# A change to a kernel

A Trainium2 kernel in raw Bass. Each change is traced through the code before it is run; then its result is given, and at the end why.

## The inputs

From the reference program:

~~~python
kernel_name = 'mk_gnn_resnorm_d4_gnn_r8_44db38'
~~~

The reference program's inputs, by name, type and shape:

~~~text
x: float32 [6250, 128]
src: int32 [100000]
dst: int32 [100000]
edge_attr_128: float32 [100000, 128]
edge_type_3: int32 [100000]
edge_weight: float32 [100000]
L0_gnn_u: float32 [64, 128]
L0_gnn_W0: float32 [128, 384]
L0_gnn_b0: float32 [128]
L0_gnn_W1: float32 [128, 128]
L0_gnn_b1: float32 [128]
L0_gnn_W2: float32 [128, 128]
L0_gnn_b2: float32 [128]
L0_gnn_g0: float32 [128]
L0_gnn_bt0: float32 [128]
L0_gnn_g1: float32 [128]
L0_gnn_bt1: float32 [128]
L0_gnn_g2: float32 [128]
L0_gnn_bt2: float32 [128]
L1_gnn_W: float32 [128, 128]
L1_gnn_b: float32 [128]
L2_gnn_Wmsg: float32 [3, 256, 128]
L2_gnn_bmsg: float32 [3, 128]
L2_gnn_Wupd: float32 [256, 128]
L2_gnn_bupd: float32 [128]
L2_gnn_gamma: float32 [128]
L2_gnn_beta: float32 [128]
L3_gnn_W: float32 [128, 128]
L3_gnn_b: float32 [128]
L3_gnn_gamma: float32 [128]
L3_gnn_beta: float32 [128]
~~~

## The kernel

This version passes the check below. Parts that the changes do not touch are left out, as marked.

~~~python
from contextlib import ExitStack
import concourse.bass as bass
from concourse import mybir
ALU = mybir.AluOpType
ACT = mybir.ActivationFunctionType
AX_X = mybir.AxisListType.X
F32 = mybir.dt.float32
BF16 = mybir.dt.bfloat16
I32 = mybir.dt.int32
U32 = mybir.dt.uint32
DVE = mybir.EngineType.DVE
PE = mybir.EngineType.PE
SP = mybir.EngineType.SP
P = 128
N = 6250
E = 100000
D = 128
TYPES = 3
# ... lines 19 to 24 left out
CB = 7
ARING = 4
# ... lines 27 to 33 left out
HB = 14
# ... lines 35 to 38 left out
BLK = 4
BLK_SHIFT = 2
MAXB = (E + (BLK - 1) * GROUPS * GROUPS) // BLK
NBLK = MAXB + P
ZSPAN = 2048
TILES = 258
RING = 6
RR = TILES // RING
assert (MAXB + GROUPS * (P - 1)) // P <= TILES and RR * RING == TILES
assert NBLK - ZSPAN <= E // BLK
HALVES = 2 * RR
# ... lines 50 to 52 left out
MIXR = TILES // MIX
assert TILES == MIX * MIXR + RING
SPAN = {1: RING, 2: MIX, 3: RING}
TURNS = {1: RR, 2: MIXR + 1, 3: RR}
BEGUN = {1: 0, 2: RR, 3: RR + MIXR + 1}
# ... lines 58 to 62 left out
P_ONE, P_TYPE, P_W, P_DST, P_SRC, P_TO = 0, 1, 4, 5, 6, 7
ONE = D
ROW_A = D + PAY
ROW_G = D + 6
AW = D + 5
# ... lines 68 to 83 left out
class Chain:
    def __init__(self, eng, sem):
        self.eng, self.sem, self.n, self.at = eng, sem, 0, None
    def mark(self, ins):
        self.n += 1
        ins.then_inc(self.sem, 1)
        return self.n if self.at is None else self.at + (self.n - self.start)
    def last(self):
        return self.n if self.at is None else self.at + (self.n - self.start)
# ... lines 93 to 96 left out
    def enter(self, i, per):
        self.start, self.per, self.at = self.n, per, i * per + self.n
    def leave(self, turns):
        assert self.n - self.start == self.per, (self.n - self.start, self.per)
        self.n = self.start + self.per * turns
        self.at = None
def gnn_kernel(nc, x, src, dst, edge_attr, edge_type, edge_weight, u, W0, b0, W1, b1, W2, b2,
               g0, bt0, g1, bt1, g2, bt2, L1W, L1b, Wmsg, bmsg, Wupd, bupd, gam2, bet2,
               W3, b3, gam3, bet3, out):
    with ExitStack() as ctx:
        def sb(name, shape, dt=F32):
            return ctx.enter_context(nc.sbuf_tensor(name, shape, dt))
# ... lines 109 to 120 left out
        big = sb("big", [P, 2 * GROUPS * D + GROUPS * AW])
        pays_raw = sb("pays_raw", [P, TILES * BLK * PAY])
        ring_raw = sb("ring_raw", [P, ARING * CB * ROW_A])
        hot_raw = sb("hot_raw", [P, RING * BLK * P])
# ... lines 125 to 129 left out
        sums = sums_flat.rearrange("p (g w) -> p g w", w=AW)
# ... lines 131 to 142 left out
        def work(at, n):
            assert at + n <= GROUPS * AW
            return sums_flat[:, at:at + n], at + n
        hot1_f, at = work(0, 2 * GROUPS * HB)
        hot1 = hot1_f.bitcast(BF16).rearrange("p (s k g c) -> p s k g c", s=2, k=2, g=GROUPS)
        hot2_f, at = work(0, 2 * GROUPS * CB)
        hot2 = hot2_f.bitcast(BF16).rearrange("p (s k g c) -> p s k g c", s=2, k=2, g=GROUPS)
        src_hot_f, at = work(2 * GROUPS * HB, CB * P)
        src_hot = src_hot_f[0:GROUPS].bitcast(F16).rearrange("p (s n) -> p s n", s=2)
        next_f, at = work(at, GROUPS)
        next_rows = next_f[0:GROUPS]
        bases_f, at = work(at, 2 * 2 * GROUPS)
        bases = bases_f[0:GROUPS].bitcast(F16).rearrange("p (s k w) -> p s k w", s=2, k=2)
        counts_f, at = work(at, CB * GROUPS)
        counts = counts_f[0:GROUPS].bitcast(F16).rearrange("p (s n) -> p s n", s=2)
        prod_f, at = work(at, CB * 2 * GROUPS)
        prod = prod_f.rearrange("p (j k g) -> p j k g", j=CB, k=2)
        junk_f, at = work(at, CB * P // 2)
        junk = junk_f.bitcast(BF16).rearrange("p (j n) -> p j n", j=CB)
        src_bc_f, at = work(at, ARING * CB * P // 2)
# ... lines 163 to 168 left out
        slot_rows = ring_raw[:, 0:RING * BLK * ROW_A].rearrange("p (s w) -> p s w", s=RING)
        node_rows = ring_raw[:, 0:RING * BLK * ROW_G].rearrange("p (s w) -> p s w", s=RING)
# ... lines 171 to 174 left out
        hots = hot_raw[:, :].rearrange("p (s n) -> p s n", s=RING)
        hots3 = hot_raw[:, :].rearrange("p (s t n) -> p s t n", s=2, t=TYPES)
        own_shares = zr[:, 2:6, :].rearrange("p (t k) d -> p t k d", k=2)
        zeros = hot_raw[:, 0:BLK * BLK * ROW_A]
        lane_ids = sb("lane_ids", [P, P])
        ident = sb("ident", [P, P])
        ident_h = sb("ident_h", [P, P], BF16)
        before = sb("before", [P, P])
# ... lines 183 to 202 left out
        first_b = sb("first_b", [GROUPS, 2, GROUPS])
        heads = sb("heads", [GROUPS, 12])
        heads_i = sb("heads_i", [GROUPS, 2], I32)
        last_b = sb("last_b", [GROUPS, GROUPS + 1], U32)
        zero_idx = sb("zero_idx", [LASTP, LASTB], U32)
        key_bc = pays_raw[:, COLS * PAY:COLS * PAY + ARING * CB * P // 2].bitcast(I16).rearrange(
            "p (s n) -> p s n", s=ARING)
        rank = sb("rank", [P, 2, CB])
        found = sb("found", [P, 2, CB, 2])
        idx_edges = sb("idx_edges", [P, ARING, CB], U32)
        blk_i = sb("blk_i", [P, CB], I32)
        tile_on = B[0:GROUPS, 0:2 * TILES].rearrange("p (k t) -> p k t", k=2)
        tile_f = B[0:1, COLS:COLS + 2 * TILES].rearrange("p (k t) -> p k t", k=2)
        back = sb("back", [P, 2, TILES])
        at_blk = sb("at_blk", [1, 2, TILES], I32)
        at_sum = sb("at_sum", [1, 2, TILES], I32)
        at_x = sb("at_x", [1, TILES], I32)
        at_msg = sb("at_msg", [1, TILES], I32)
        local0 = B[:, 2 * COLS:2 * COLS + TILES]
        away = B[:, 3 * COLS:3 * COLS + 2 * TILES].rearrange("p (k t) -> p k t", k=2)
        to_blk = sb("to_blk", [P, TILES], U32)
        idx_blk = sb("idx_blk", [P, RING], U32)
# ... lines 225 to 231 stand in the diff
        rstd = sb("rstd", [P, GROUPS])
        nmr = sb("nmr", [P, GROUPS])
        rcnt = sb("rcnt", [P, GROUPS])
        ctype = sb("ctype", [P, TYPES, GROUPS])
        dinv = sb("dinv", [P, GROUPS])
        deg = sb("deg", [P, 3, GROUPS])
        wraw = zt[:, 0:6, :]
        wT = sb("wT", [P, 6, D])
        wcat = sb("wcat", [P, 8, D])
        w3 = sb("w3", [P, D])
        cols = sb("cols", [P, 13])
        bc_src = A[0:1, 0:VECTORS * D]
        bc = sb("bc", [P, VECTORS, D])
        bias0 = sb("bias0", [P, 1])
        bn_st = sb("bn_st", [P, NBN, 6])
        bn_mv = sb("bn_mv", [P, 2])
        bn_c = sb("bn_c", [P, 4, 4])
        ps = ctx.enter_context(nc.psum_tensor("ps", [P, 8, 512], F32))
        lanes_turned = ps[0:LCOLS, 6:8, :].rearrange("p b n -> p (b n)").bitcast(BF16)[:, 0:LTURNS * P].rearrange(
            "p (q n) -> p q n", q=LTURNS)
        lane_turn = zr[0:LCOLS, :, :].rearrange("p j d -> p (j d)")[:, 0:LTURNS * P // 2].bitcast(BF16).rearrange(
            "p (q n) -> p q n", q=LTURNS)
        lane_bc = [v[:, :, :].rearrange("p j d -> p (j d)")[:, 0:LANE_SETS * BLK * P // 2].bitcast(BF16).rearrange(
            "p (r n) -> p r n", r=LANE_SETS) for v in (zr, zt)]
        def bank(b, n=512):
            return ps[:, b, 0:n]
# ... lines 258 to 278 left out
        lanes_chain, lanes_ready = sem("lanes_chain"), sem("lanes_ready")
        rows_in = [sem(f"rows_in{r}") for r in range(RING)]
        kept, hot_ready, products, added = sem("kept"), sem("hot_ready"), sem("products"), sem("added")
        cols_ready, shown, src_hots, gathered, staged = (sem(s) for s in (
            "cols_ready", "shown", "src_hots", "gathered", "staged"))
# ... lines 284 to 307 left out
        def tslot(j, base=0):
            return ps[:, base + j // 4, (j % 4) * D:(j % 4 + 1) * D]
        def tslots(base=0):
            return banks(base, STEP * D)
# ... lines 312 to 339 left out
        def _(sp):
# ... lines 341 to 360 left out
            def load_keys(r, a):
                for to, v, n in ((key_bc, key_rows, P), (src_bc, src_rows, P // 2)):
                    sp.dma_start(to[0:n, a, :], v[bass.ds(r * CB, CB), :].rearrange("c n -> (c n)")[None, :].broadcast_to(
# ... lines 364 to 410 left out
            def load_tiles(q):
                table, rows, k = (slots, slot_rows, 0) if q == 0 else (gbuf, node_rows, 1)
                with sp.Fori(0, RR) as i:
                    at = loaded(at_blk, k, i, SP, MAXB)
                    for r in range(RING):
                        sp.wait_ge(products, i * RING + (q * TILES + r + 1))
                        if q < 2:
                            sp.wait_ge(kept, i * RING + (q * TILES + r + 1))
                        sp.dma_start(rows[:, r, :], table[bass.ds(at[r], P), :]).then_inc(rows_in[r], 16)
# ... lines 420 to 422 left out
            for layer in range(1, 4):
                if layer == 2:
# ... lines 425 to 431 left out
                    with sp.Fori(0, MIXR + 1) as i:
                        for r in range(RING):
                            sp.wait_ge(src_hots, i * RING + (TILES - RING + r + 1))
                            sp.sem_inc(issued, 1)
                            sp.dma_start(lane_bc[r // LANE_SETS][:, r % LANE_SETS, :],
                                         lane_rows[bass.ds(i * (MIX * BLK) + r * BLK, BLK), :].rearrange(
                                             "c n -> (c n)")[None, :].broadcast_to([P, BLK * P])).then_inc(rows_in[r], 16)
                    sp.wait_ge(fetched_sent, 16 * MIXR)
                for r in range(RING):
                    sp.wait_ge(sent[r], 16 * (BEGUN[layer] + TURNS[layer]))
                load_tiles(layer)
# ... lines 443 to 454 left out
        def _(pool):
# ... lines 456 to 459 left out
            for k, by in ((0, 64), (1, 1)):
                steps.mark(pool.iota(group_f[:, k, :, :], [[by, GROUPS], [0, HB]], base=0, channel_multiplier=0,
                                     allow_small_or_imprecise_dtypes=True))
            pool.iota(lane_ids[:, :], [[1, P]], base=1, channel_multiplier=0,
                      allow_small_or_imprecise_dtypes=True).then_inc(consts, 1)
            pool.iota(row64[:, :], [[0, 1]], base=0, channel_multiplier=64,
                      allow_small_or_imprecise_dtypes=True).then_inc(consts, 1)
            pool.iota(row128[:, :], [[0, 1]], base=0, channel_multiplier=-P,
                      allow_small_or_imprecise_dtypes=True).then_inc(consts, 1)
            pool.iota(row_t[:, :], [[P, TYPES]], base=1 - P, channel_multiplier=1,
                      allow_small_or_imprecise_dtypes=True).then_inc(consts, 1)
            pool.iota(tile_ids[:, :], [[1, TILES]], base=0, channel_multiplier=0,
# ... lines 472 to 476 left out
            pool.affine_select(out=before[:, :], in_=ones[:, :], pattern=[[1, P]], base=0,
                               channel_multiplier=-1, compare_op=ALU.is_gt, fill=0.0).then_inc(consts, 1)
            pool.affine_select(out=ident[:, :], in_=ones[:, :], pattern=[[-1, P]], base=0,
                               channel_multiplier=1, compare_op=ALU.is_equal, fill=0.0).then_inc(consts, 1)
# ... lines 481 to 485 left out
            for t in range(TYPES):
                pool.tensor_scalar(pay8[:, :, P_TYPE + t], type_i, float(t), None, ALU.is_equal).then_inc(pays_ready, 1)
            pool.tensor_copy(pay8[:, :, P_W], w_f).then_inc(pays_ready, 1)
            pool.tensor_scalar(pay8[:, :, P_DST], dst_i, 1.0, None, ALU.add).then_inc(pays_ready, 1)
            pool.tensor_scalar(pay8[:, :, P_SRC], src_i, 1.0, None, ALU.add).then_inc(pays_ready, 1)
# ... lines 491 to 497 left out
                    bounds_check=NBLK - 1, oob_is_err=False).then_inc(last_zero, 16)
            pool.wait_ge(last_zero, 16 * LASTB)
            pool.sem_inc(issued, 1)
            edges = slots.rearrange("b (k w) -> (b k) w", k=BLK)
            def scatter_edges(i, u, arrived, lanes=(P,) * CB):
                pool.wait_ge(staged_a, i * ARING + (u + 1))
                pool.sem_inc(issued, 1)
                pool.wait_ge(placed, i * ARING + (u + 1))
                pool.sem_inc(issued, 1)
                pool.wait_ge(edge_in[u], arrived)
                pool.sem_inc(issued, 1)
                for j, n in enumerate(lanes):
                    pool.indirect_dma_start(
                        edges, bass.IndirectOffsetOnAxis(idx_edges[0:n, u, j:j + 1], 0),
                        edge_rows[0:n, u, j, :], None).then_inc(scattered[u], 16)
            with pool.Fori(0, ROUNDS - 1) as i:
                for u in range(ARING):
                    scatter_edges(i, u, i * 16 + 16)
            for u in range(ARING - 1):
                scatter_edges(ROUNDS - 1, u, 16 * ROUNDS)
            scatter_edges(ROUNDS - 1, ARING - 1, 16 * ROUNDS + 16, (P,) * LEFT + (TAIL,))
            steps = Chain(pool, lanes_chain)
            key_s = pays_raw[:, :].rearrange("p (t k w) -> p t k w", k=BLK, w=PAY)
# ... lines 521 to 530 stand in the diff
            steps.link(pool.tensor_tensor(away[:, 0, :], away[:, 0, :], key_s[:, :, 0, P_TO], ALU.add))
            pool.tensor_copy(to_blk[:, :], away[:, 0, :]).then_inc(lanes_ready, 1)
            for t, by in ((0, -P), (2, P)):
                part = big[:, 2 * GROUPS * D - TILES * BLK:2 * GROUPS * D].rearrange("p (t k) -> p t k", k=BLK)
                steps.link(pool.tensor_scalar(part, key_s[:, :, :, P_TYPE + t], float(by), None, ALU.mult))
                steps.link(pool.tensor_tensor(lane_f, lane_f, part, ALU.add))
            steps.mark(pool.tensor_copy(fetch_list[:, :, BLK], away[:, 0, RING:MIX * MIXR:MIX]))
            far = key_s[:, RING:MIX * MIXR:MIX]
            steps.mark(pool.tensor_scalar(fetch_g, far[:, :, :, P_TYPE + 2], 2.0, None, ALU.mult))
            steps.link(pool.tensor_scalar(fetch_f, far[:, :, :, P_SRC], float(TYPES), -float(TYPES), ALU.mult, ALU.add))
            steps.link(pool.tensor_tensor(fetch_f, fetch_f, far[:, :, :, P_TYPE + 1], ALU.add))
            steps.link(pool.tensor_tensor(fetch_f, fetch_f, fetch_g, ALU.add))
# ... lines 543 to 549 stand in the diff
                    pool.sem_inc(issued, 1)
                    pool.indirect_dma_start(
                        gbuf, bass.IndirectOffsetOnAxis(idx_blk[:, r:r + 1], 0), node_rows[:, r, :], None,
                        bounds_check=NBLK - 1, oob_is_err=False).then_inc(sent[r], 16)
                def fetch_messages(i, k):
                    if k == 0:
                        pool.wait_ge(fetch_listed, i + 1)
                        pool.sem_inc(issued, 1)
                    pool.indirect_dma_start(
                        fetched_rows[:, k, 0:D], None, msg_rows,
                        bass.IndirectOffsetOnAxis(fetch_idx[:, k:k + 1], 0)).then_inc(fetched, 16)
                def scatter_fetched(i):
                    pool.wait_ge(fetched, i * (16 * BLK) + 16 * BLK)
                    pool.sem_inc(issued, 1)
                    pool.indirect_dma_start(
                        gbuf, bass.IndirectOffsetOnAxis(fetch_idx[:, BLK:BLK + 1], 0),
                        fetched_rows[:, :, :].rearrange("p k w -> p (k w)"), None,
                        bounds_check=NBLK - 1, oob_is_err=False).then_inc(fetched_sent, 16)
                if layer == 2:
                    pool.wait_ge(msgs_out, 16 * STEPS)
                    pool.sem_inc(issued, 1)
                    with pool.Fori(0, MIXR) as i:
                        for r in range(RING):
# ... lines 573 to 578 left out
                else:
                    with pool.Fori(0, RR) as i:
# ... lines 581 to 584 left out
            pool.wait_ge(gathered, RING * (1 + BEGUN[3]))
            pool.memset(sums_flat, 0.0).then_inc(sums_zero2, 1)
            def add_own(i, first, count=2):
# ... lines 588 to 591 left out
                pool.tensor_tensor(b, b, bc[:, 2 + TYPES:3 + TYPES, :].broadcast_to([P, count, D]), ALU.add)
# ... lines 593 to 598 left out
            for i in range(STEPS):
                t = Bt[:, i * STEP:(i + 1) * STEP, :]
                pool.wait_ge(b_normed, (i + 1) * STEP)
                pool.tensor_tensor(t, t, bc[:, 0:1, :].broadcast_to([P, STEP, D]), ALU.mult).then_inc(scaled_b, 1)
                pool.wait_ge(scaled_b, i + 1)
                pool.tensor_tensor(t, t, bc[:, 1:2, :].broadcast_to([P, STEP, D]), ALU.add).then_inc(
# ... lines 605 to 610 left out
        def _(act):
            act.sem_inc(staged, 3)
            act.sem_inc(kept, RING)
            def place_batch(i, u):
# ... lines 615 to 619 left out
                act.copy(counts[:, u % 2, :], counts_of(u % 2)).then_inc(counts_taken, 1)
                if not first_of(i):
                    act.wait_ge(scattered[u], i * (16 * CB))
                act.copy(edge_rows[:, u, :, D:D + P_TO], pay8[:, bass.ds(r * CB, CB), 0:P_TO]).then_inc(staged_a, 1)
            def turn_nodes(i, js):
                for j in js:
                    g = i * STEP + j
                    act.copy(zr[:, j, :], X[:, bass.ds(g, 1), :].rearrange("p a d -> p (a d)")).then_inc(
                        prep_in, 1)
                    act.wait_ge(xt_done, g + 1)
                    act.copy(A[:, bass.ds(g * D, D)], bank(7, D)).then_inc(xt_copied, 1)
            act.wait_ge(keys_t, 2)
            act.copy(src_t, turned_keys(0)).then_inc(src_t_out, 1)
# ... lines 633 to 637 left out
            for k in range(6):
                act.wait_ge(prep_t, k + 1)
                act.copy(wT[:, k, :], bank(7, D)).then_inc(prep_out, 1)
            for k in range(2):
                act.wait_ge(prep_t, 6 + k + 1)
                n = min(4, VECTORS - 4 * k)
                act.copy(bc[:, 4 * k:4 * k + n, :].rearrange("p k d -> p (k d)"), bank(7, n * D)).then_inc(
                    prep_out, 1)
            act.wait_ge(prep_t, 9)
            act.activation(bias0[:, :], ps[:, 7, 0:1], ACT.Identity, bias=cols[:, 1:2]).then_inc(prep_out, 1)
            act.wait_ge(x_in, 32)
            with act.Fori(2, 2 + STEPS) as i:
                for u in range(ARING):
                    place_batch(i, u)
                    turn_nodes(i - 2, range(2 * u, min(2 * u + 2, STEP)))
            with act.Fori(2 + STEPS, ROUNDS) as i:
                for u in range(ARING):
                    place_batch(i, u)
            def keep(q):
                with act.Fori(0, RR) as i:
                    for r in range(RING):
                        act.wait_ge(rows_in[r], i * 16 + (16 * RR * q + 16))
                        if q == 0:
                            act.copy(pays[:, bass.ds(i * RING + r, 1), :].rearrange("p a (k w) -> p (a k) w", k=BLK),
# ... lines 662 to 669 stand in the diff
                    for r in range(RING):
                        act.wait_ge(gathered, i * RING + (RING + base + r + 1))
                        if layer > 1 or not first_of(i):
# ... lines 673 to 679 stand in the diff
                                ins = act.activation(rows[:, j, 0:D], parts[:, j, :], ACT.Copy,
                                                     scale=pays_raw[:, bass.ds(at * (BLK * PAY) + (j * PAY + P_W), 1)])
                        else:
                            ins = act.copy(rows[:, :, 0:D], parts)
                        if layer == 1:
                            ins = act.copy(rows[:, :, D:ROW_G], pays[:, bass.ds(at, 1), :].rearrange(
                                "p a (k w) -> p (a k) w", k=BLK)[:, :, 0:ROW_G - D])
                        ins.then_inc(staged, 1)
                        if layer == 2 and r == 0 and mixed:
                            if not first_of(i):
                                act.wait_ge(fetched_sent, i * 16)
                            act.copy(fetch_idx[:, :], fetch_list[:, bass.ds(i, 1), :].rearrange(
                                "p a k -> p (a k)")).then_inc(fetch_listed, 1)
                if layer == 1:
                    act.wait_ge(turned_lanes, 1)
                    act.copy(lane_turn, lanes_turned).then_inc(lane_rows_made, 1)
                send_tiles(0)
                if layer == 2:
                    with act.Fori(1, 1 + STEPS) as i:
                        send_tiles(i)
                        normalise(X, i - 1, st["g2"]["z"], STEP, x_normed)
                with act.Fori(1 + STEPS if layer == 2 else 1, TURNS[layer] - (layer == 2)) as i:
                    send_tiles(i)
                if layer == 2:
                    send_tiles(MIXR, False)
            keep(0)
            def copy_t(stage, i):
                act.wait_ge(st[stage]["t"], i + 1)
                act.copy(zt_flat, tslots()).then_inc(st[stage]["c"], 1)
            def relu_cols(stage, i, bias):
                for h in range(2):
                    act.wait_ge(st[stage]["m"], i * 2 + (h + 1))
                    act.activation(A[:, bass.ds(i * (2 * HALF) + h * HALF, HALF)], bank(2 + h, HALF),
                                   ACT.Relu, bias=bias).then_inc(st[stage]["r"], 1)
            def bn_sqrt(k):
                act.wait_ge(bnsd_in, k + 1)
                act.activation(bn_c[:, k, 0:1], bn_mv[:, 1:2], ACT.Sqrt, bias=eps_col[:, :]).then_inc(
# ... lines 717 to 727 left out
            def affine_all(stage, k):
                def affine_cols(i):
                    for j in range(STEP):
                        act.activation(zr[:, j, :], A[:, bass.ds((i * STEP + j) * D, D)], ACT.Identity,
                                       bias=bn_c[:, k, 3:4], scale=bn_c[:, k, 2:3]).then_inc(st[stage]["z"], 1)
# ... lines 733 to 738 left out
            def ln_sqrt(k, i=None):
                part = slice(None) if i is None else bass.ds(i * STEP, STEP)
                act.wait_ge(mv_done, sum(MV_COUNT[:k - 1]) + 1 if i is None else i + (sum(MV_COUNT[:k - 1]) + 1))
                act.activation(sd[:, part], mv[:, 1, part], ACT.Sqrt,
                               bias=eps_col[:, :]).then_inc(sd_done, 1)
            def normalise(v, i, ready, count, done):
                act.wait_ge(ready, i * count + count)
                for j in range(STEP):
                    g = i * STEP + j
                    t = v[:, bass.ds(g, 1), :].rearrange("p a d -> p (a d)")
                    act.activation(t, t, ACT.Identity, bias=nmr[:, bass.ds(g, 1)],
# ... lines 750 to 755 left out
            def g2_copy(i):
# ... lines 757 to 759 left out
                act.copy(zt2[:, :, :].rearrange("p j d -> p (j d)"), tslots(4)).then_inc(st["g2"]["c"], 1)
            def g2_operands(i):
                act.wait_ge(f1_scaled, i + 1)
                for j in range(STEP):
                    g = i * STEP + j
                    act.activation(zr2[:, j, :], X[:, bass.ds(g, 1), :].rearrange("p a d -> p (a d)"),
                                   ACT.Identity, bias=nmr[:, bass.ds(g, 1)],
# ... lines 767 to 788 left out
            def own_in(i, first, count=2):
                if not first_of(i):
                    act.wait_ge(st["h2"]["t"], i)
                for k in range(count):
                    ins = act.copy(zr[:, k, :], X[:, bass.ds(first + k, 1), :].rearrange("p a d -> p (a d)"))
                ins.then_inc(st["h2"]["z"], 1)
            def own_t(i, count=2):
# ... lines 796 to 798 left out
                act.copy(zt_flat[:, 0:count * D], bank(4, count * D)).then_inc(st["h2"]["c"], 1)
            def own_scaled(i, first, count=2):
# ... lines 801 to 803 left out
                for k in range(count):
                    for t in range(TYPES):
                        to = At[:, bass.ds(first + k, 1), :].rearrange("p a d -> p (a d)") if t == 0 else own_shares[:, t - 1, k, :]
                        act.activation(to, ps[:, 5 + k, t * D:(t + 1) * D], ACT.Copy,
                                       scale=ctype[:, t, bass.ds(first + k, 1)])
                act.copy(Bt[:, bass.ds(first, count), :],
# ... lines 810 to 841 left out
            with act.Fori(0, STEPS) as i:
                for j in range(Z_CUT, STEP):
                    g = i * STEP + j
                    ins = act.activation(At[:, bass.ds(g, 1), :].rearrange("p a d -> p (a d)"),
                                         X[:, bass.ds(g, 1), :].rearrange("p a d -> p (a d)"), ACT.Identity,
                                         bias=small[:, 1, bass.ds(g, 1)], scale=small[:, 0, bass.ds(g, 1)])
# ... lines 848 to 865 left out
            with act.Fori(0, STEPS) as i:
                for j in range(Y_CUT, STEP):
                    g = i * STEP + j
                    t = X[:, bass.ds(g, 1), :].rearrange("p a d -> p (a d)")
                    act.activation(t, t, ACT.Identity, bias=nmr[:, bass.ds(g, 1)],
                                   scale=rstd[:, bass.ds(g, 1)]).then_inc(y_ready2, 1)
        @block.tensor
        def _(pe):
            pe.sem_inc(products, RING)
            pe.sem_inc(gathered, RING)
# ... lines 876 to 905 left out
            def count_batch(i, u):
                r, s = i * ARING + u, u % 2
                for j in range(CB):
                    ins = pe.matmul(counts_of(s)[:, j * GROUPS:].rearrange("p (n g) -> p n g", g=GROUPS),
                                    hot2[:, s, 0, :, j],
                                    hot2[:, s, 1, :, j][:, None, :].broadcast_to([P, CB - j, GROUPS]),
                                    start=j == 0, stop=j == CB - 1, skip_group_check=True)
                ins.then_inc(counted, 1)
            def look_up(u, j):
                s = u % 2
                to, hot = looked_up(s)[:, j, 0:2 * GROUPS], src_hot[:, s, j * P:(j + 1) * P]
                pe.matmul(to, hot, bases[:, s, 0, :], start=True, stop=False, skip_group_check=True)
                ins = pe.matmul(to, hot, bases[:, s, 1, :], start=False, stop=j == 0, skip_group_check=True)
                if j:
                    ins = pe.matmul(to[:, 0:GROUPS], hot, counts[:, s, (j - 1) * GROUPS:j * GROUPS], start=False,
# ... lines 921 to 942 left out
            for k in range(6):
                if k:
                    pe.wait_ge(prep_out, k)
                pe.transpose(bank(7, D), wraw[:, k, :], ident[:, :]).then_inc(prep_t, 1)
            pe.wait_ge(prep_out, 6)
            for k in range(2):
# ... lines 949 to 951 left out
                pe.matmul(bank(7, n), ones[0:1, :], bc_src[0:1, 4 * k * D:4 * k * D + n],
# ... lines 953 to 956 left out
            with pe.Fori(2, 2 + STEPS) as i:
                for u in range(ARING):
                    look_up_batch(i, u)
                    for j in range(2 * u, min(2 * u + 2, STEP)):
                        pe.wait_ge(prep_in, (i - 2) * STEP + (j + 1))
                        pe.transpose(bank(7, D), zr[:, j, :], ident[:, :]).then_inc(xt_done, 1)
# ... lines 963 to 970 left out
            for k, b in ((0, 5), (1, 1)):
                pe.matmul(bank(b, TILES), row128[0:GROUPS, 0:1].broadcast_to([GROUPS, P]), tile_on[:, k, :],
                          start=True, stop=True)
                pe.matmul(bank(b + 1, TILES), heads[:, 8 + k:9 + k].broadcast_to([GROUPS, P]), tile_on[:, k, :],
                          start=True, stop=True)
                pe.matmul(bank(b + 2, TILES), ones[0:GROUPS, :], tile_on[:, k, :],
                          start=True, stop=True).then_inc(tile_done, 1)
            def reduce(q):
                width = ONE + 1 if q == 0 else AW if q == 1 else D
                def one_round(i, beside=False):
                    for r in range(RING):
                        t = i * RING + r
                        rows = (slot_rows if q == 0 else node_rows)[:, r, :].rearrange("p (k w) -> p k w", k=BLK)
                        pe.wait_ge(hot_ready, t + (q * TILES + 1))
                        pe.wait_ge(added, t + (q * TILES + 1))
                        pe.wait_ge(rows_in[r], i * 16 + (16 * (RR * q + (MIXR + 1) * (q // 2)) + 16))
                        for j in range(BLK):
                            ins = pe.matmul(bank(r % 3, width), hots[:, r, j * P:(j + 1) * P], rows[:, j, 0:width],
                                            start=j == 0, stop=j == BLK - 1)
                        ins.then_inc(products, 1)
                        if beside and r == 0:
                            own_turn(i + 1)
                        if beside and r == RING // 2:
                            own_wide(i + 1)
                if q == 2:
                    with pe.Fori(0, OWN_SETS) as i:
                        one_round(i, True)
                with pe.Fori(OWN_SETS if q == 2 else 0, RR) as i:
                    one_round(i)
            def gather(layer):
                base = BEGUN[layer] * RING
                nodes = X[:, :, :].rearrange("p g d -> p (g d)") if layer == 1 else A
                def show_lanes(i, r):
                    h, k = r // (RING // 2), r % (RING // 2)
                    pe.wait_ge(cols_ready, i * 2 + ((layer // 2) * HALVES + h + 1))
                    for j in range(BLK):
                        ins = pe.matmul(bank(r % 3)[:, j * P:(j + 1) * P],
                                        lane_cols[:, h, k * BLK + j:k * BLK + j + 1].broadcast_to([P, P]),
                                        ident_h[:, :], start=True, stop=True)
                    ins.then_inc(shown, 1)
                def gather_tiles(i, ahead=RING):
                    at = loaded(at_msg if layer == 2 else at_x, None, i, PE, (GROUPS - 1) * D * (TYPES if layer == 2 else 1),
# ... lines 1013 to 1021 stand in the diff
                                                    msgs_flat[:, bass.ds(at[r] + t * D, D)],
                                                    start=t == 0, stop=t == TYPES - 1)
                            else:
                                ins = pe.matmul(to, hots[:, r, j * P:(j + 1) * P], nodes[:, bass.ds(at[r], D)],
                                                start=True, stop=True)
                        ins.then_inc(gathered, 1)
                        if layer != 2 and r < ahead:
                            show_lanes(i + (r + 3) // RING, (r + 3) % RING)
                if layer == 1:
                    pe.wait_ge(lanes_ready, 4)
                    for q in range(LTURNS):
                        ins = pe.transpose(lanes_turned[:, q, :], lanes_t[:, q * LCOLS:(q + 1) * LCOLS], ident_h[:, :])
                    ins.then_inc(turned_lanes, 1)
                if layer != 2:
                    for r in range(3):
                        show_lanes(0, r)
                with pe.Fori(0, TURNS[layer] - 1) as i:
                    gather_tiles(i)
                gather_tiles(TURNS[layer] - 1, RING - 3)
            def own_turn(i, count=2):
                pe.wait_ge(st["h2"]["z"], i + 1)
                if not first_of(i):
                    pe.wait_ge(st["h2"]["c"], i)
                for k in range(count):
                    ins = pe.transpose(bank(4, count * D)[:, k * D:(k + 1) * D], zr[:, k, :], ident[:, :])
                ins.then_inc(st["h2"]["t"], 1)
            def own_wide(i, count=2):
# ... lines 1049 to 1051 left out
                for k in range(count):
                    ins = pe.matmul(bank(5 + k), zt[:, k, :],
# ... lines 1054 to 1056 left out
            def turn(stage, i, operands=zr, base=0):
                for j in range(STEP):
                    pe.wait_ge(st[stage]["z"], i * STEP + (j + 1))
                    ins = pe.transpose(tslot(j, base), operands[:, j, :], ident[:, :])
                ins.then_inc(st[stage]["t"], 1)
            reduce(0)
            def mlp0(i):
                for h in range(2):
                    pe.matmul(bank(2 + h, HALF), wT[:, 0, :],
                              A[:, bass.ds(i * (2 * HALF) + h * HALF, HALF)], start=True, stop=False)
                    pe.matmul(bank(2 + h, HALF), wT[:, 1, :],
# ... lines 1068 to 1076 left out
            for k, stage in ((1, "mlp1"), (2, "mlp2")):
                def sublayer(i):
                    for h in range(2):
                        pe.matmul(bank(2 + h, HALF), wT[:, 2 + k, :],
# ... lines 1081 to 1103 left out
            def g2_wide(i):
                pe.wait_ge(st["g2"]["c"], i + 1)
                for j in range(STEP):
                    pe.wait_ge(st["g2"]["r"], i * STEP + (j + (2 if j == 0 else 1)))
                    pe.matmul(bank(6 + j % 2, TYPES * D), zt2[:, j, :],
# ... lines 1109 to 1153 left out
            def f3(i):
                for h in range(2):
                    pe.matmul(bank(2 + h, HALF), w3[:, :], zt_flat[:, h * HALF:(h + 1) * HALF],
# ... lines 1157 to 1169 left out
        def _(dve):
# ... lines 1171 to 1188 left out
            def hot_pairs(b, s):
                dve.tensor_tensor(hot1[:, s], sg[:, :, None, bass.ds(b * HB, HB)].broadcast_to([P, 2, GROUPS, HB]),
                                  group_e[:, :, :, :], ALU.is_equal).then_inc(hot1_ready, 1)
# ... lines 1192 to 1202 left out
            def ceil_shift(to, to_i, of, up, shift):
                link(dve.tensor_scalar(to, of, float(up), None, ALU.add))
                link(dve.tensor_copy(to_i, to))
                link(dve.tensor_scalar(to_i, to_i, shift, None, ALU.arith_shift_right))
                return dve.tensor_copy(to, to_i)
# ... lines 1208 to 1228 left out
            link(dve.tensor_scalar(blocks_f[:, 2, :], blocks_f[:, 0, :], 0.0, NOWHERE, ALU.is_equal, ALU.mult))
# ... lines 1230 to 1241 left out
            def show(i, u):
                r, s = i * ARING + u, u % 2
                dve.tensor_tensor(hot2[:, s], sg[:, :, None, bass.ds(r * CB, CB)].broadcast_to([P, 2, GROUPS, CB]),
                                  group_e[:, :, :, 0:CB], ALU.is_equal).then_inc(hot2_ready, 1)
                dve.wait_ge(key_in[u], i * 32 + 32)
                dve.tensor_scalar(src_hot[:, s, :], src_bc[0:GROUPS, u, :], row64[0:GROUPS, :], None, ALU.is_equal).then_inc(
# ... lines 1248 to 1250 left out
                for j in range(CB):
                    ins = dve.scalar_tensor_tensor(out=junk[:, j, :], in0=key_bc[:, u, j * P:(j + 1) * P], scalar=key_f[:, bass.ds(r * CB + j, 1)],
                                                   in1=before[:, :], op0=ALU.is_equal, op1=ALU.mult,
# ... lines 1254 to 1256 left out
            def next_bases(i, u):
                r, s = i * ARING + u, u % 2
                to = bases[:, 1 - s, :, 0:GROUPS]
# ... lines 1260 to 1265 left out
                dve.tensor_copy(to[:, 0, :], next_rows).then_inc(bases_steps, 1)
                dve.wait_ge(bases_steps, r * 2 + 2)
                dve.tensor_tensor(to[:, 1, :], next_rows, to[:, 0, :], ALU.subtract).then_inc(bases_ready, 1)
            def place(i, u):
                r, s = i * ARING + u, u % 2
                dve.wait_ge(looked, r + 1)
                dve.tensor_tensor(prod[:, :, :, :],
                                  looked_up(s)[:, :, 0:2 * GROUPS].rearrange("p j (k g) -> p j k g", k=2),
                                  hot2[:, s, 1].rearrange("p g j -> p j g")[:, :, None, :].broadcast_to(
# ... lines 1275 to 1289 left out
            def place_round(i, ahead=ARING):
                for u in range(ARING):
                    if u < ahead:
# ... lines 1293 to 1303 left out
                mark(dve.tensor_scalar(tile_on[:, k, :], tile_ids[:, :], heads[:, 6 + k:7 + k], None, ALU.is_ge))
            link(dve.tensor_scalar(tile_f[:, 0, :], tile_ids[0:1, :], float(P), -float(MAXB), ALU.mult, ALU.add))
            for k in range(2):
                link(dve.scalar_tensor_tensor(out=tile_on[:, k, :], in0=tile_ids[:, :], scalar=heads[:, 10 + k:11 + k],
                                              in1=tile_on[:, k, :], op0=ALU.is_lt, op1=ALU.mult))
            dve.sem_inc(tile_ready, 1)
            dve.wait_ge(looked, BATCHES)
            link(dve.memset(sums_flat, 0.0))
            for k, b in ((0, 5), (1, 1)):
                dve.wait_ge(tile_done, k + 1)
                mark(dve.tensor_copy(back[:, k, :], bank(b, TILES)))
                link(dve.tensor_tensor(tile_f[:, 1, :], tile_f[:, 0, :], ps[0:1, b + 2, 0:TILES], ALU.mult))
                link(dve.scalar_tensor_tensor(out=at_blk[:, k, :], in0=tile_f[:, 1, :], scalar=float(MAXB),
                                              in1=ps[0:1, b + 1, 0:TILES], op0=ALU.add, op1=ALU.add))
                mark(dve.tensor_scalar(at_sum[:, k, :], back[0:1, k, :], -AW / P, None, ALU.mult))
                if k == 0:
                    mark(dve.tensor_scalar(at_x[:, :], back[0:1, 0, :], -1.0, None, ALU.mult))
                    mark(dve.tensor_scalar(at_msg[:, :], back[0:1, 0, :], -float(TYPES), None, ALU.mult))
            wait(chain.last())
            dve.sem_inc(at_ready, 1)
            def reduce(q, sums_from=None):
                width = ONE + 1 if q == 0 else AW if q == 1 else D
                k = 0 if q == 0 else 1
# ... lines 1327 to 1358 stand in the diff
                half = RING // 2 * BLK
                def take_cols(i, h):
                    dve.tensor_copy(lane_cols[:, h, :], lanes[:, bass.ds(i * (2 * half) + h * half, half)]).then_inc(
                        cols_ready, 1)
                def one_hots(i, ahead=True):
                    for r in range(RING):
                        if layer == 2:
                            dve.wait_ge(rows_in[r], i * 16 + (16 * RR * 2 + 16))
                            dve.wait_ge(gathered, i * RING + (base + RING - 2 + r + 1))
                            for t in range(TYPES):
                                ins = dve.tensor_scalar(hots3[:, r % 2, t, :],
                                                        lane_bc[r // LANE_SETS][:, r % LANE_SETS, :], row_t[:, t:t + 1], None,
                                                        ALU.is_equal)
                        else:
                            dve.wait_ge(shown, i * RING + (layer // 2 * TILES + r + 1))
                            dve.wait_ge(gathered, i * RING + (base + r + 1))
                            ins = dve.tensor_scalar(hots[:, r, :], bank(r % 3), row_t[:, 1:2], None, ALU.is_equal)
                        ins.then_inc(src_hots, 1)
                        if layer != 2 and ahead and r % (RING // 2) == RING // 2 - 1:
                            take_cols(i + 1, r // (RING // 2))
                if layer != 2:
                    take_cols(0, 0)
                    take_cols(0, 1)
                with dve.Fori(0, TURNS[layer] - 1) as i:
                    one_hots(i)
                one_hots(TURNS[layer] - 1, False)
# ... lines 1385 to 1417 left out
            def normalised(to, v, g):
                return dve.tensor_scalar(to, tile(v, g), rstd[:, bass.ds(g, 1)], nmr[:, bass.ds(g, 1)],
# ... lines 1420 to 1470 left out
            dve.wait_ge(lanes_ready, 4)
# ... lines 1472 to 1474 left out
            link(dve.tensor_scalar(deg[:, 0, :], sums[:, :, AW - 1], 1.0, None, ALU.add))
# ... lines 1476 to 1488 left out
            def f1_results(i, messages=None, operands=None):
                dve.wait_ge(st["f1"]["m"], i + 1)
                link(dve.tensor_tensor(grouped(tslots(2)), grouped(tslots(2)),
                                       bc[:, 3 + TYPES:4 + TYPES, :].broadcast_to([P, STEP, D]), ALU.add))
# ... lines 1493 to 1503 left out
            def g2_results(i, js=range(STEP)):
                for j in js:
                    dve.wait_ge(st["g2"]["m"], i * STEP + (j + 1))
                    dve.tensor_tensor(tile(msgs, i * STEP + j), bank(6 + j % 2, TYPES * D),
# ... lines 1508 to 1535 left out
            dve.wait_ge(gathered, RING * (1 + BEGUN[3]))
# ... lines 1537 to 1560 left out
                chain.enter(i, 7)
                f2_results(i, i + 2)
                chain.leave(STEPS - 2)
            f2_results(STEPS - 2)
            f2_results(STEPS - 1)
            ln_count[0] += 1
            def add_gelu(i):
                dve.wait_ge(gelu_done, i + 1)
                link(dve.scalar_tensor_tensor(out=step_of(X, i), in0=step_of(X, i), scalar=2.0,
                                              in1=step_of(Bt, i), op0=ALU.mult, op1=ALU.add))
                group_stats(X, i)
            with dve.Fori(0, STEPS) as i:
                chain.enter(i, 1)
                add_gelu(i)
                chain.leave(STEPS)
            layer_norm_scale()
            mark(dve.tensor_tensor(small[:, 0, :], rstd[:, :], dinv[:, :], ALU.mult))
            link(dve.tensor_tensor(small[:, 1, :], nmr[:, :], dinv[:, :], ALU.mult))
            dve.sem_inc(z_scaled, 1)
            with dve.Fori(0, STEPS) as i:
                for j in range(Z_CUT):
                    g = i * STEP + j
                    ins = dve.tensor_scalar(tile(At, g), tile(X, g), small[:, 0, bass.ds(g, 1)],
# ... lines 1584 to 1589 stand in the diff
                    g = i * STEP + j
                    dve.scalar_tensor_tensor(out=zr[:, j, :], in0=tile(sums, g)[:, 0:D],
                                             scalar=dinv[:, bass.ds(g, 1)], in1=tile(At, g),
                                             op0=ALU.mult, op1=ALU.add).then_inc(st["f3"]["z"], 1)
            dve.wait_ge(loops_ready, GROUPS)
            blocks = 0
            for i in range(STEPS):
                if i:
                    dve.wait_ge(st["f3"]["t"], i)
                f3_operands(i)
                if i > 1:
                    dve.wait_ge(st["f3"]["r"], 2 * (i - 1))
                    while (blocks + 1) * BN_COLS <= (i - 1) * STEP * P:
                        column_stats(blocks)
                        blocks += 1
            batch_norm(3, "f3", blocks)[1].then_inc(bn_in, 1)
            dve.wait_ge(x_normed, 2 * GROUPS)
            add_to_nodes("x3")
            dve.sem_inc(y_scaled, 1)
            with dve.Fori(0, STEPS) as i:
                for j in range(Y_CUT):
                    g = i * STEP + j
                    normalised(tile(X, g), X, g).then_inc(y_ready, 1)
# ... lines 1613 to 1632 left out
~~~

## The check

Each version is built for the chip and then run in the instruction-level simulator with its race detector on. The run must end, and the outputs must be finite and agree with the reference within bounds. A version can fail by a data race, a semaphore race, a deadlock, NaN or inf, wrong values, a read of memory that it has not written, or a refusal by the build. The simulator fills memory that was never written with NaN and refuses most reads of bytes that still belong to an earlier tile. The race detector takes semaphore waits and drains, with what follows from them, as order. Queue order serves between TensorE's matmuls and transposes, except in the row-tile case below; on another engine it does not order a compute instruction's write after an earlier compute instruction's read, whatever the distance. It also counts as data races, when nothing orders them, two engines on one PSUM bank and 32-partition quadrant, reads included; two matmuls from different row tiles of one tiling mode into one bank and quadrant; and two Pool instructions in which different Q7 cores both read or both write the same 16 partitions, the cores being counted from each operand's start partition. A wait on an engine's compute instruction covers its earlier compute instructions. Most reads of SBUF or PSUM bytes last written under another tensor's name are refused, padding included.

## Change 1, to the kernel above

~~~diff
--- before.py
+++ after.py
@@ -225,7 +225,7 @@
         lanes = sb("lanes", [P, TILES * BLK], BF16)
         lanes_t = sb("lanes_t", [P, TILES * BLK], BF16)
         lane_cols = sb("lane_cols", [P, 2, RING // 2 * BLK], BF16)
-        dst_key = sb("dst_key", [P, TILES * BLK])
+        dst_lane = sb("dst_lane", [P, TILES * BLK])
         stats = sb("stats", [P, GROUPS, 6])
         mv = sb("mv", [P, 2, GROUPS])
         sd = sb("sd", [P, GROUPS])
@@ -521,10 +521,10 @@
             pool.wait_ge(kept, RING + TILES)
             pool.wait_ge(at_ready, 1)
             steps.mark(pool.tensor_tensor(local0[:, :], key_s[:, :, 0, P_SRC], back[:, 0, :], ALU.add))
-            lane_f = dst_key[:, :].rearrange("p (t k) -> p t k", k=BLK)
+            lane_f = dst_lane[:, :].rearrange("p (t k) -> p t k", k=BLK)
             steps.link(pool.tensor_tensor(lane_f, key_s[:, :, :, P_SRC],
                                           back[:, 0, :, None].broadcast_to([P, TILES, BLK]), ALU.add))
-            pool.tensor_copy(lanes[:, :], dst_key[:, :]).then_inc(lanes_ready, 1)
+            pool.tensor_copy(lanes[:, :], dst_lane[:, :]).then_inc(lanes_ready, 1)
             steps.mark(pool.tensor_scalar(away[:, 0, :], local0[:, :], 0.5, NOWHERE, ALU.is_lt, ALU.mult))
             steps.link(pool.tensor_scalar(away[:, 1, :], local0[:, :], P + 0.5, NOWHERE, ALU.is_gt, ALU.mult))
             steps.link(pool.tensor_tensor(away[:, 0, :], away[:, 0, :], away[:, 1, :], ALU.add))
@@ -543,7 +543,7 @@
             steps.link(pool.tensor_scalar(fetch_f, fetch_f, 0.0, None, ALU.max))
             pool.tensor_copy(fetch_list[:, :, 0:BLK], fetch_f).then_inc(lanes_ready, 1)
             pool.wait_ge(lanes_ready, 3)
-            pool.tensor_copy(lanes_t[:, :], dst_key[:, :]).then_inc(lanes_ready, 1)
+            pool.tensor_copy(lanes_t[:, :], dst_lane[:, :]).then_inc(lanes_ready, 1)
             def scatter_blocks(layer):
                 def scatter_block(i, r):
                     pool.wait_ge(staged, i * RING + (BEGUN[layer] * RING + 3 + r + 1))
@@ -662,8 +662,9 @@
                                      slot_rows[:, r, :].rearrange("p (k w) -> p k w", k=BLK)[:, :, D:ROW_A]).then_inc(
                                 kept, 1)
                         else:
-                            act.copy(dst_key[:, bass.ds(i * (RING * BLK) + r * BLK, BLK)],
-                                     node_rows[:, r, :].rearrange("p (k w) -> p k w", k=BLK)[:, :, AW]).then_inc(kept, 1)
+                            act.activation(dst_lane[:, bass.ds(i * (RING * BLK) + r * BLK, BLK)],
+                                           node_rows[:, r, :].rearrange("p (k w) -> p k w", k=BLK)[:, :, AW],
+                                           ACT.Identity, bias=back[:, 1, bass.ds(i * RING + r, 1)]).then_inc(kept, 1)
             def send(layer):
                 base = BEGUN[layer] * RING
                 def send_tiles(i, mixed=True):
@@ -673,7 +674,7 @@
                             act.wait_ge(sent[r], i * 16 + 16 * BEGUN[layer])
                         act.copy(idx_blk[:, r:r + 1], to_blk[:, bass.ds(i * SPAN[layer] + r, 1)])
                         rows = node_rows[:, r, :].rearrange("p (k w) -> p k w", k=BLK)
-                        parts = bank(3 + r % 3).rearrange("p (k d) -> p k d", k=BLK)
+                        parts = bank(r if layer == 2 else 3 + r % 3).rearrange("p (k d) -> p k d", k=BLK)
                         at = i * SPAN[layer] + r
                         if layer == 3:
                             for j in range(BLK):
@@ -1013,9 +1014,9 @@
                                 SPAN[layer])
                     for r in range(RING):
                         pe.wait_ge(src_hots, i * RING + (base + r + 1))
-                        pe.wait_ge(staged, i * RING + (base + r + 1))
+                        pe.wait_ge(staged, i * RING + (base + r + 1 - (3 if layer == 2 else 0)))
                         for j in range(BLK):
-                            to = bank(3 + r % 3)[:, j * P:(j + 1) * P]
+                            to = bank(r if layer == 2 else 3 + r % 3)[:, j * P:(j + 1) * P]
                             if layer == 2:
                                 for t in range(TYPES):
                                     ins = pe.matmul(to, hots3[:, r % 2, t, j * P:(j + 1) * P],
@@ -1327,32 +1328,41 @@
                 def one_hot(i, r):
                     dve.wait_ge(products, i * RING + (q * TILES + r + 1))
                     at = i * RING + r
-                    if q < 2:
-                        dve.wait_ge(rows_in[r], i * 16 + (16 * RR * q + 16))
-                        rows = (slot_rows if q == 0 else node_rows)[:, r, :].rearrange("p (k w) -> p k w", k=BLK)
-                        key = rows[:, :, (D + P_SRC if q == 0 else AW):][:, :, 0:1]
-                    else:
-                        key = dst_key[:, bass.ds(at * BLK, BLK)][:, :, None]
+                    dve.wait_ge(rows_in[r], i * 16 + (16 * RR * q + 16))
+                    rows = (slot_rows if q == 0 else node_rows)[:, r, :].rearrange("p (k w) -> p k w", k=BLK)
+                    key = rows[:, :, (D + P_SRC if q == 0 else AW):][:, :, 0:1]
                     dve.scalar_tensor_tensor(out=hots[:, r, :].rearrange("p (k d) -> p k d", k=BLK),
                                              in0=key.broadcast_to([P, BLK, P]), scalar=back[:, k, bass.ds(at, 1)],
                                              in1=lane_ids[:, None, :].broadcast_to([P, BLK, P]),
                                              op0=ALU.add, op1=ALU.is_equal).then_inc(hot_ready, 1)
-                def tiles(i, ahead=RING):
+                def two_hots(i, h):
+                    dve.wait_ge(products, i * RING + (q * TILES + 2 * h + 2))
+                    lane = dst_lane[:, bass.ds(i * (RING * BLK) + 2 * h * BLK, 2 * BLK)][:, :, None]
+                    dve.tensor_tensor(hot_raw[:, 2 * h * BLK * P:(2 * h + 2) * BLK * P].rearrange("p (k d) -> p k d", d=P),
+                                      lane.broadcast_to([P, 2 * BLK, P]),
+                                      lane_ids[:, None, :].broadcast_to([P, 2 * BLK, P]), ALU.is_equal).then_inc(hot_ready, 2)
+                def tiles(i, more=True):
                     at = loaded(at_sum, k, i, DVE, (GROUPS - 1) * AW)
                     for r in range(RING):
                         dve.wait_ge(products, i * RING + (q * TILES + RING + r + 1))
                         dve.wait_ge(added, i * RING + (q * TILES + r + 3))
                         to = sums_flat[:, bass.ds(at[r], width)]
                         dve.tensor_tensor(to, to, bank(r % 3, width), ALU.add).then_inc(added, 1)
-                        if r < ahead:
+                        if q < 2 and (more or r < RING - 3):
                             one_hot(i + (r + 3) // RING, (r + 3) % RING)
-                for r in range(3):
-                    one_hot(0, r)
+                        if q > 1 and r % 2 and (more or r < 2):
+                            two_hots(i + (r + 3) // RING, (r + 3) % RING // 2)
+                if q < 2:
+                    for r in range(3):
+                        one_hot(0, r)
+                else:
+                    for h in range(2):
+                        two_hots(0, h)
                 if sums_from is not None:
                     dve.wait_ge(*sums_from)
                 with dve.Fori(0, RR - 1) as i:
                     tiles(i)
-                tiles(RR - 1, RING - 3)
+                tiles(RR - 1, False)
                 dve.wait_ge(added, 3 + (q + 1) * TILES)
             def source_hots(layer):
                 base = BEGUN[layer] * RING
@@ -1584,6 +1594,7 @@
                                             small[:, 1, bass.ds(g, 1)], ALU.mult, ALU.add)
                 ins.then_inc(st["g3"]["r"], 1)
             source_hots(3)
+            dve.wait_ge(gathered, RING * (1 + BEGUN[3] + TURNS[3]))
             reduce(3, (sums_zero2, 2))
             def f3_operands(i):
                 for j in range(STEP):
~~~

### Trace

1. The hunks in order.
   - The SBUF tensor `dst_key` is renamed `dst_lane`, same shape [P, 1032] F32.
   - Pool's `lane_f` and the copies to `lanes` and `lanes_t` use the new name.
   - ACT `keep(1)` becomes `activation(... Identity, bias=back[:, 1, i*RING+r])`, storing key plus back.
   - ACT `send_tiles` and PE `gather_tiles`: for layer 2, PSUM bank `r` (0..5) replaces `3 + r % 3`.
   - PE's `staged` wait is lowered by 3 for layer 2.
   - DVE `reduce`: `one_hot` serves q<2 only; `two_hots` builds two tiles at once for q=2,3, adding 2 to `hot_ready`. The tail flag `ahead` becomes `more`.
   - DVE waits on `gathered` before `reduce(3)`.

2. Rename. Pool writes `dst_lane` as `lane_f`, then copies it. `keep(1)` later overwrites it. That ACT write must follow Pool's `lanes_t` copy, which gives `lanes_ready` 4. In `keep(1)` ACT waits on `rows_in[r]` at 16*RR+16, which needs SP's `load_tiles(1)`, which follows `sent[r]` waits for layer 1, hence Pool's `scatter_block`s, issued after the `lanes_t` copy and gated on `gathered` after `lanes_ready` 4 by PE. Closed by `pe.wait_ge(lanes_ready, 4)`.

3. `keep(1)` operands. Output is [P, 4] F32 in SBUF, input is a strided [P, 4], and bias is [P, 1] F32 from `back`, a pointer operand, legal on ACT. `back` is written by DVE with `mark`, followed by `wait(chain.last())` and `dve.sem_inc(at_ready, 1)`. Pool waits `at_ready` before its chain, and ACT is behind Pool through `lanes_ready`, `turned_lanes` and `lane_rows_made`-side waits: ACT waits `turned_lanes`, which PE raises after `lanes_ready` 4. Ordered. `back[:, 1]` is not rewritten in printed lines.

4. Value. Before: is_equal(key + back, lane_ids) in fp32. After: fma(key, 1, back), then is_equal. Both are integers of modest size, so the sum is exact. Identity appears elsewhere with bias, so its result on integers is the same class of operation. The ScalarE page gives Identity a budget of 1 ULP; with a linear cubic the result of integers is exact under Horner if segments carry d0 = x0, d1 = 1: x0 + (x' - x0), exact for such values. Inputs that are unwritten-lane keys (0) are covered as before.

5. Can DVE read `dst_lane` before ACT wrote it? `two_hots` waits only on `products`. For q=2, `products` at 2*TILES+2h+2 with initial RING=6: first trip 516+2 = 518, so 512 matmuls done. PE's `reduce(1)` itself waits on `rows_in`, `hot_ready` and `added`, not on `kept`. ACT's `kept` could lag. However SP `load_tiles(2)` waits for layer 2 sending, and layer 2 tiles run on ACT after `keep(1)` in program order. DVE `reduce(2)` follows `source_hots(2)`, whose later `gathered` waits rest on PE's `staged`, raised by ACT after `keep(1)`. Since `gathered` for layer 2 tile 6 requires `staged` for layer 2, and `source_hots(2)` waits `gathered` up to base+RING-2+RING at its last trip, ACT is past `keep(1)`. A semaphore wait on an ACT compute instruction covers earlier ACT compute ones. Closed.

6. Layer 2 `hots3` overlap. `hots3` halves `hot_raw` into two slots of 3*512; `hots` slots are 512. The last two layer 2 tiles use both halves. `reduce(2)`'s `two_hots(0, 0)` writes slots 0 and 1, in the first half. Who orders it behind PE's last gather reads of `hots3`? The printed line `dve.wait_ge(gathered, RING * (1 + BEGUN[3]))` comes before, with BEGUN[3]*6 = TILES + (MIXR+1)*6: all layer 2 gathers. Closed for q=2. For q=3 the new wait `RING * (1 + BEGUN[3] + TURNS[3])` counts 6 + all layers, which is exactly the total PE reaches. Reachable, not over.

7. `two_hots` counts. h covers tiles 2h, 2h+1. Product wait base: the old `one_hot` for tile t waited q*TILES + t + 1, which with initial 6 means tile t-6's matmul done (t+1-6 = t-5 products of this q). For 2h+1: t+1 = 2h+2, matching. Prologue h=0,1 covers tiles 0..3. In `tiles`, r=1: (r+3)//6 = 0, 4//2 = 2 → h=2, tiles 4,5. r=3: i+1, 0//2 = 0 → tiles 0,1 of next. r=5: i+1, 8%6 = 2 → h=1, tiles 2,3. Last trip, `more` False: r=1 only gives h=2. Total per q: 2 + 3*42 + 1 = 129 pairs = 258. Matches TILES = 258, RR = 43.

8. Deadlock question for the pairing. At r=1 in round i, DVE waits for products for tiles 4,5 of round i: i*6 + qT + 6, i.e. products of tile up to previous round's 5. Already passed. At r=3, next i, h=0: (i+1)*6 + qT + 2 = tiles 0,1 of round i done; r=3 waited products to tile 3. At r=5, h=1: tiles 2,3 done. Always already satisfied. PE needs `hot_ready` t + qT + 1: at r=3's wait for tile 3 of round 0, prologue gave 4. At r=4,5, r=1 gave 6. Closed.

9. `hot_ready` increments: total is still 258 per q, step of 2 by a DVE instruction; `hot_ready` is waited with ge. PE for tile 2h sees both at once. A compute increment of 2 has a parallel in `act.sem_inc(staged, 3)`, though that is a sequencer op, while `then_inc(hot_ready, 2)` rides on an engine instruction; the Trainium skill states compute semaphores go by 1. Bass's notes say compute semaphores can increment by 1, which is a permission. `act.sem_inc` and DMA's 16 show larger amounts exist; the form stays a modest doubt.

10. `two_hots` shapes: `hot_raw` [P, 3072], slice 1024 wide → k=8, d=128. `lane` [P, 8, 1] broadcast to [P, 8, 128]; `lane_ids` broadcast to [P, 8, 128]. All F32, SBUF, partition 0 start, legal.

11. `rows_in` in `one_hot` was restricted to q<2 and is now unconditional, with calls limited to q<2. Fine. For q≥2 DVE does not touch rows; PE waits `rows_in` itself.

12. Layer 2 banks 0..5. Who else uses them during layer 2? Layer 2 does not call `show_lanes` (`layer != 2`), so banks 0..2 lack that user. `g2_wide` uses banks 6 + j%2 and `tslots(4)` is banks 4,5 (6 at STEP=7: 7 slots*128 = 2 banks). ACT's `normalise(X, ...)` is SBUF only. Layer 2's gather on PE follows g2; ACT `g2_copy` of banks 4,5 precedes. f1's `tslots(2)` in banks 2,3 is read by DVE `f1_results`, including the in-place add. Does PE's first gather into bank 2 or 3 wait for that? PE waits `src_hots` for layer 2, raised by DVE in `source_hots(2)` after f1 and g2 results in DVE order, a wait that covers earlier DVE instructions. ACT's readers of banks 0..3 precede its last g2 operands; those feed DVE's `g2_results`. Closed.

13. `staged` for layer 2. Initial 3. Old: wait base+r+1 with 3 credit means tile t-3 staged. New: base+r+1-3 → t+1-3-3 = t-5 staged, so tile t-6 copied out: correct for six banks. First tiles: t=0 needs staged base-2, i.e. layer 1 staged through base-5 of base tiles. Layer 1's last tiles used banks 3..5: tile base-1 in bank 5, base-2 in bank 4, base-3 in bank 3. Layer 2 t=3 (bank 3) requires staged base+1, i.e. base-2 tiles staged, including index base-3. t=4 needs base-1, t=5 needs base. Exact fit, and DVE waits close it earlier anyway.

14. Entry to layer 3. Layer 2 ends with r=0..5 in banks 0..5. Layer 3's tile 0 uses bank 3, with wait base3+1: base3-2 tiles staged, so the bank-3 tile at index base3-3 is done; bank 4, 5 likewise. Layer 3's `show_lanes` writes banks 0..2, and `reduce(2)` in between also writes them. Do those wait for ACT's copies of layer 2 tiles 0..2? `reduce(2)` PE waits `rows_in`, from SP after `sent[r]`, from Pool after `staged` for all layer 2 tiles. Closed. `own_turn(0)` uses bank 4 and `own_wide` banks 5,6: when run before `reduce(2)`, the last layer 2 tiles in banks 4 and 5 still being copied by ACT is the question. ACT's own `st["h2"]["z"]` from `own_in` follows `send` in ACT order, and PE's `own_turn` waits on it; `own_wide` is later. Closed.

15. ACT `send` side reads `bank(r)` after `gathered` RING+base+r+1; the PSUM read against PE writing bank r+1 differs in bank. DVE in layer 2 uses `lane_bc` in SBUF, no PSUM bank 0..2.

16. Forecast. No step reached a failure. The riskiest access is layer 2's use of banks 0..2, closed by `src_hots` on entry and `rows_in` behind `sent` on exit. Second is `two_hots` over `hots3`, closed by the `gathered` waits. The increment by 2 and left-out lines hold the remaining doubt. A pass is expected.

Verdict before the run: it passes the check (chance of passing: 77 in 100).

### Result

The version passed the check. It also gave the right result on a Trainium2 chip.

## Why change 1 passed

A near version failed with a data race:

~~~text
RaceCondition: Single-core race (core 0)
WRITE(hot_raw) without proper synchronization with prior op READ(hot_raw) which is PE instruction #13934, but this WRITE is only synchronized with PE instructions through #13933.
Prior Instruction I-6220 :  PE Matmult out=[dt.float32@ps_set+1536:[[4096, 128], [1, 128]]] in=[dt.float32@big_set:R[PE_tmp_6218][[19061, 128], [1, 128]], dt.float32@hot_raw_set+1536:[[3072, 128], [1, 128]]] start_tensor_calc=True stop_tensor_calc=True tile_size=(128, 128) tile_position=(0, 0) 
[cut]
~~~

From that version to this one:

~~~diff
--- before.py
+++ after.py
@@ -1595,4 +1595,5 @@
                 ins.then_inc(st["g3"]["r"], 1)
             source_hots(3)
+            dve.wait_ge(gathered, RING * (1 + BEGUN[3] + TURNS[3]))
             reduce(3, (sums_zero2, 2))
             def f3_operands(i):
~~~

The easiest break is the prologue of `reduce(3, ...)`. `two_hots(0, 0)` and `two_hots(0, 1)` write slots 0 to 3 of `hot_raw`, while `gather(3)` may still read slot 3. Pitches of 4096 and 3072 show that the message counts elements: +1536 is `ps` bank 3 and `hot_raw` slot 3, column block 0. That fits a layer 3 gather with r = 3, j = 0.

Before the added line, DVE's latest news of PE came from `source_hots(3)`. Its last `shown` wait is for r = 5, and `show_lanes` for that tile follows gather r = 2. So PE was known through #13933, likely that last `show_lanes` matmul. #13934 is next, and the write is likely `two_hots(0, 1)`; the message does not name it.

The old prologue, `for r in range(3): one_hot(0, r)`, wrote slots 0 to 2 only, which `shown` covered. Slot 3 came after a `products` wait.

`dve.wait_ge(gathered, RING * (1 + BEGUN[3] + TURNS[3]))` equals 6 starting credits plus every tile that PE gathers in the three layers, so it is reachable and covers the last read. The rule, from the check and the message: a write must be ordered after PE's read by a wait.

The trace in hindsight. Step 6 decided it: the new wait covers all layer 3 gathers. It lists only slots 0 and 1 and misses that `two_hots(0, 1)` reaches slot 3, past what `shown` orders.

False: step 5, "512 matmuls done": 518 - 6 = 512 tiles, four matmuls each, 2048. Step 5 also gives "base+RING-2+RING at its last trip": that is the first trip; the last adds 6 * MIXR. Step 12, "6 at STEP=7": `base + j // 4` ends at 4 + 6 // 4 = 5. Step 16, "over `hots3`", holds for q = 2 only: for q = 3 the buffer holds `hots`.

Steps 6, 12 and 14 rest partly on left-out call order; step 4's coefficients are a guess. The run settles step 9's increment of 2 for this build, in simulator and on chip.

To carry over. When a prologue that writes ahead is widened, check for each added slot which wait orders its first write after the previous phase's last read; a wait that covered three slots may stop short of the fourth.
